# A change to a kernel

A Trainium2 kernel in Tile for eight cores. Each change is traced through the code before it is run; then its result is given, and at the end why.

## The inputs

From the reference program:

~~~python
kernel_name = 'mk_vit_tower_d1_tok_img1024_r4_361add'
~~~

The reference program's inputs, by name, type and shape, before any split over the cores:

~~~text
x: bfloat16 [16, 1, 1024, 256]
L0_tok_W1: bfloat16 [256, 128]
L0_tok_b1: bfloat16 [128]
L0_tok_W2: bfloat16 [128, 1]
L0_tok_b2: bfloat16 [1]
L0_attn_W_k: bfloat16 [256, 256]
L0_attn_W_v: bfloat16 [256, 256]
L0_attn_W_q: bfloat16 [256, 256]
L0_ffn_W1: bfloat16 [8, 1024, 256]
L0_ffn_b1: bfloat16 [8, 1024]
L0_ffn_W2: bfloat16 [8, 256, 1024]
L0_ffn_b2: bfloat16 [8, 256]
~~~

## The kernel

This version passes the check below.

~~~python
import concourse.bass as bass
import concourse.tile as tile
from concourse import mybir
from concourse.libnrt import PhysicalAddress, get_dma_mask_from_physical, logical_to_physical_core_id
from concourse.masks import make_identity
F32 = mybir.dt.float32
BF = mybir.dt.bfloat16
AF = mybir.ActivationFunctionType
OP = mybir.AluOpType
ET = mybir.EngineType
T = 16
D = 256
NH = 16
HW = 1024
def input_shard_spec():
    c = ("core_a", "core_b", "hbm")
    return {
        "x": (None, None, c, None),
        "L0_ffn_W1": (c, None, None),
        "L0_ffn_b1": (c, None),
        "L0_ffn_W2": (c, None, None),
        "L0_ffn_b2": (c, None),
    }
def kernel(tc, ins, outs):
    nc = tc.nc
    x = ins["x"]
    out = outs[0]
    PE, ACT, DVE, POOL = nc.tensor, nc.scalar, nc.vector, nc.gpsimd
    BATCHES = [(0, 2), (2, 4), (4, 6)] + [(u, u + 1) for u in range(6, T)]
    GROUPS = [(u, u + 2) for u in range(0, 8, 2)] + [(u, u + 1) for u in range(8, T)]
    from contextlib import ExitStack
    with ExitStack() as es:
        es.enter_context(nc.allow_low_precision(reason="bf16 state and activations"))
        cp = es.enter_context(tc.sbuf_pool(name="const", bufs=1))
        sp = es.enter_context(tc.sbuf_pool(name="state", bufs=2))
        wp = es.enter_context(tc.sbuf_pool(name="work", bufs=2))
        xs = cp.tile([128, T, D], BF, name="xs")
        xv = x[:, 0, :, :].rearrange("t b d -> b t d")
        wn = cp.tile([128, 3, 2, D], BF, name="wn")
        w1 = cp.tile([128, 8, D], BF, name="w1")
        w2 = cp.tile([128, 2, 1024], BF, name="w2")
        b1 = cp.tile([128, 8], BF, name="b1")
        b2 = cp.tile([128, D], BF, name="b2")
        def ldx(eng, i):
            eng.dma_start(out=xs[:, 4 * i:4 * i + 4, :], in_=xv[:, 4 * i:4 * i + 4, :])
        def ldw(eng, i):
            nm = ("L0_attn_W_k", "L0_attn_W_q", "L0_attn_W_v")[i]
            eng.dma_start(out=wn[:, i], in_=ins[nm][:, :].rearrange("(c p) d -> p c d", p=128))
        ident = cp.tile([128, 128], BF, name="ident")
        nident = cp.tile([128, 128], BF, name="nident")
        eps = cp.tile([128, 1], F32, name="eps")
        sel = cp.tile([128, 128], BF, name="sel")
        mhalf = cp.tile([128, 4], F32, name="mhalf")
        scr = cp.tile([128, 1], F32, name="scr")
        wT = cp.tile([128, 2, 3 * D], BF, name="wT")
        xT = cp.tile([128, 2, T * 128], BF, name="xT")
        cdiag = cp.tile([128, 128], BF, name="cdiag")
        coff = cp.tile([128, 128], BF, name="coff")
        dg = cp.tile([128, T, 128], BF, name="dg")
        ev = cp.tile([128, T], F32, name="ev")
        vr = cp.tile([128, T], F32, name="vr")
        sd = cp.tile([128, T], F32, name="sd")
        wr = cp.tile([128, 2, 3 * D], BF, name="wr")
        qs = cp.tile([128, T, D], BF, name="qs")
        kn = cp.tile([128, T, D], BF, name="kn")
        mr = cp.tile([128, 2 * D], BF, name="mr")
        mg = cp.tile([128, 2 * D], BF, name="mg")
        cg = cp.tile([128, D], BF, name="cg")
        mall = cp.tile([128, 8, 2 * D], BF, name="mall")
        call = cp.tile([128, 8, D], BF, name="call")
        ybuf = cp.tile([128, T, D], BF, name="ybuf")
        recv = [cp.tile([128, 7, t1 - t0, D], BF, name=f"recv{t0}") for (t0, t1) in BATCHES]
        hbuf = cp.tile([128, T, D], BF, name="hbuf")
        st = cp.tile([128, T, 6], F32, name="st")
        mv = cp.tile([128, T, 2], F32, name="mv")
        rs = cp.tile([128, T], F32, name="rs")
        ks = cp.tile([128, T, 32], F32, name="ks")
        st2 = cp.tile([128, T, 6], F32, name="st2")
        mv2 = cp.tile([128, T, 2], F32, name="mv2")
        ve2 = cp.tile([128, T], F32, name="ve2")
        rs2 = cp.tile([128, T], F32, name="rs2")
        w2T = cp.tile([128, 8, D], BF, name="w2T")
        kb = cp.tile([128, T, D], BF, name="kb")
        kr = cp.tile([128, T, 32], BF, name="kr")
        groups = [list(range(8))]
        es.enter_context(tc.manual_schedule(engines={ET.PE, ET.Activation, ET.DVE, ET.Pool}))
        POOL.memset(b2[:], 0.0)
        for i in range(2):
            nc.sync.dma_start(out=xs[:, 2 * i:2 * i + 2, :], in_=xv[:, 2 * i:2 * i + 2, :])
        ldw(nc.scalar, 0)
        ldx(nc.scalar, 1)
        ldw(nc.sync, 2)
        ldw(nc.sync, 1)
        ldx(nc.sync, 2)
        ldx(nc.sync, 3)
        nc.sync.dma_start(out=w2[:], in_=ins["L0_ffn_W2"][0].rearrange("(c p) o -> p c o", p=128))
        nc.sync.dma_start(out=w1[:], in_=ins["L0_ffn_W1"][0].rearrange("(c p) d -> p c d", p=128))
        nc.sync.dma_start(out=b1[:], in_=ins["L0_ffn_b1"][0].rearrange("(c p) -> p c", p=128))
        nc.sync.dma_start(out=b2[0:1, :], in_=ins["L0_ffn_b2"][:, :])
        DVE.memset(eps[:], 1e-5)
        ACT.activation(scr[:], eps[:], AF.Sqrt)
        make_identity(nc, ident[:])
        DVE.tensor_scalar(nident[:], ident[:], -1.0, None, OP.mult)
        POOL.memset(coff[:], -1.0 / D)
        DVE.tensor_tensor(cdiag[:], ident[:], coff[:], OP.add)
        POOL.memset(sel[:], 0.0)
        POOL.memset(sel[0:1, :], 1.0)
        POOL.memset(mhalf[:], -0.5)
        POOL.memset(cg[:], 0.0)
        def rstt(b):
            DVE.scalar_tensor_tensor(ks[:, 4 * b:4 * b + 4, :], sd[:, 4 * b:4 * b + 4].unsqueeze(2).broadcast_to([128, 4, 32]), 1e-6, ks[:, 4 * b:4 * b + 4, :], OP.mult, OP.add)
            DVE.tensor_tensor(ks[:, 4 * b:4 * b + 4, :], ks[:, 4 * b:4 * b + 4, :], sd[:, 4 * b:4 * b + 4].unsqueeze(2).broadcast_to([128, 4, 32]), OP.mult)
        def rstt_pool(b):
            k3 = ks[:, 4 * b:4 * b + 4, :]
            POOL.tensor_tensor(k3, k3, sd[:, 4 * b:4 * b + 4].unsqueeze(2).broadcast_to([128, 4, 32]), OP.mult)
            POOL.tensor_tensor(k3, k3, ev[:, 4 * b:4 * b + 4].unsqueeze(2).broadcast_to([128, 4, 32]), OP.add)
        def rrec(b, t0=0, t1=4):
            DVE.reciprocal(kr[:, 4 * b + t0:4 * b + t1, :].rearrange("p t n -> p (t n)"), ks[:, 4 * b + t0:4 * b + t1, :].rearrange("p t n -> p (t n)"))
        def knmul(b, t0=0, t1=4):
            n = t1 - t0
            DVE.tensor_tensor(
                kn[:, 4 * b + t0:4 * b + t1, :].rearrange("p t (c j n) -> p (t c) j n", c=2, j=8),
                kb[:, 4 * b + t0:4 * b + t1, :].rearrange("p t (c j n) -> p (t c) j n", c=2, j=8),
                kr[:, 4 * b + t0:4 * b + t1, :].rearrange("p t (c n) -> p (t c) n", c=2).unsqueeze(2).broadcast_to([128, 2 * n, 8, NH]),
                OP.mult)
        def diag(t, eng):
            if eng is POOL:
                POOL.tensor_tensor(dg[:, t, :], nident[:], vr[:, t:t + 1].broadcast_to([128, 128]), OP.mult)
            elif eng is ACT:
                ACT.activation(dg[:, t, :], nident[:], AF.Copy, scale=vr[:, t:t + 1])
            else:
                DVE.tensor_scalar(dg[:, t, :], nident[:], vr[:, t:t + 1], None, OP.mult)
        p1 = es.enter_context(tc.psum_pool(name="p1", bufs=1))
        def bank(name):
            return p1.tile([128, 512], F32, name=name)
        rot = {"a": 0, "b": 0}
        ROT = {"a": ("A0", "A1", "z"), "b": ("sqp", "qp", "pt", "dps0")}
        def rbank(r):
            rot[r] += 1
            return bank(ROT[r][(rot[r] - 1) % len(ROT[r])])
        def bfv(t):
            return t[:].bitcast(BF)
        if True:
            POOLSQ = (0, 1, 3, 5)
            ACTSQ = (2,)
            pks = {}
            sqs = {}
            wps = {}
            def wtr(m):
                wps[m] = bfv(rbank("a"))[:, 0:512].rearrange("p (a c b) -> p a c b", a=2, c=2)
                for kc in range(2):
                    for c in range(2):
                        PE.transpose(wps[m][:, kc, c, :], wn[:, m, c, kc * 128:(kc + 1) * 128], ident[:])
            def wcp(m, kc, eng):
                o_ = wr[:, kc, m * D:(m + 1) * D].rearrange("p (c j n) -> p c j n", c=2, j=8)
                i_ = wps[m][:, kc].rearrange("p c (n j) -> p c j n", j=8)
                (ACT.copy if eng is ACT else DVE.tensor_copy)(o_, i_)
            def wcen(m):
                p = rbank("b")[:].rearrange("p (a c) -> p a c", a=2)
                for kc in range(2):
                    for k2 in range(2):
                        PE.matmul(p[:, kc, :], (cdiag if k2 == kc else coff)[:], wr[:, k2, m * D:(m + 1) * D], start=k2 == 0, stop=k2 == 1)
                wps[m] = p
            def wfin(m):
                ACT.copy(wT[:, :, m * D:(m + 1) * D], wps[m])
            def m_trans0(nm, u):
                p = bfv(bank(nm)).rearrange("p (u c h i) -> p u c h i", u=2, c=2, h=2)
                for v in range(2):
                    for c in range(2):
                        for hc in range(2):
                            PE.transpose(p[:, v, c, hc, :], w2[:, hc, (2 * (u + v) + c) * 128:(2 * (u + v) + c + 1) * 128], ident[:])
                wps[10 + u] = p
            def m_tcopy(u, eng=None):
                v = u % 2
                (DVE.tensor_copy if eng is DVE else ACT.copy)(w2T[:, 2 * u:2 * u + 2, :].rearrange("p c (h o) -> p c h o", h=2), wps[10 + u - v][:, v])
            def stats(u):
                for t in (2 * u, 2 * u + 1):
                    DVE.bn_stats(st[:, t, :], xs[:, t, :])
            def aggr(u):
                for t in (2 * u, 2 * u + 1):
                    DVE.bn_aggr(mv[:, t, :], st[:, t, :])
            def vareps(a, b):
                DVE.tensor_scalar(vr[:, a:b], mv[:, a:b, 1], 1e-5, None, OP.add)
            def stdv(a, b):
                ACT.activation(sd[:, a:b], vr[:, a:b], AF.Sqrt)
            pts0 = {}
            def xtr(u):
                pts0[u] = bfv(rbank("a"))[:, 0:512].rearrange("p (a c b) -> p a c b", a=2, c=2)
                for i in range(2):
                    for kc in range(2):
                        PE.transpose(pts0[u][:, i, kc, :], xs[:, 2 * u + i, kc * 128:(kc + 1) * 128], ident[:])
            def xcp(u, eng):
                o_ = xT[:, :, 2 * u * 128:(2 * u + 2) * 128].rearrange("p k (i b) -> p i k b", i=2)
                (ACT.copy if eng is ACT else DVE.tensor_copy)(o_, pts0[u])
            def kproj(u):
                pk = rbank("b")[:].rearrange("p (a c) -> p a c", a=2)
                for i in range(2):
                    t = 2 * u + i
                    for kc in range(2):
                        PE.matmul(pk[:, i, :], xT[:, kc, t * 128:(t + 1) * 128], wT[:, kc, 0:D], start=kc == 0, stop=kc == 1)
                pks[u] = pk
            def kcopy(u):
                ACT.copy(kb[:, 2 * u:2 * u + 2, :], pks[u])
                sqs[u] = hbuf[:, 2 * u:2 * u + 2, :]
                kv = kb[:, 2 * u:2 * u + 2, :]
                if u in ACTSQ:
                    ACT.activation(sqs[u], pks[u], AF.Square)
                else:
                    if u in POOLSQ:
                        POOL.tensor_tensor(sqs[u], kv, kv, OP.mult)
            def dsq(u):
                kv = kb[:, 2 * u:2 * u + 2, :]
                DVE.tensor_tensor(sqs[u], kv, kv, OP.mult)
            kps = {}
            def kred(b):
                kp = rbank("a")[:, 0:128]
                for i in range(2):
                    sv = sqs[2 * b + i].rearrange("p t (c j n) -> p j t c n", c=2, j=8)
                    for j in range(8):
                        PE.matmul(kp[:, i * 64:(i + 1) * 64].rearrange("p (t c n) -> p t c n", t=2, c=2), ident[:], sv[:, j], start=j == 0 and i == 0, stop=j == 7, skip_group_check=True)
                kps[b] = kp
            def ksqrt(b):
                ACT.activation(ks[:, 4 * b:4 * b + 4, :].rearrange("p t n -> p (t n)"), kps[b], AF.Sqrt)
            warm = bank("dps1")
            def fill2(n):
                w = bank("A0")
                for i in range(n):
                    PE.matmul(w[:, 0:128], ident[:], nident[:], start=True, stop=True, skip_group_check=True)
            def fill(n):
                for i in range(n):
                    PE.matmul(warm[:, 0:128], ident[:], nident[:], start=True, stop=True, skip_group_check=True)
            fill(14)
            xtr(0)
            stats(0)
            xcp(0, DVE)
            wtr(0)
            wcp(0, 0, ACT)
            wcp(0, 1, DVE)
            xtr(1)
            fill(2)
            xcp(1, DVE)
            wcen(0)
            wfin(0)
            aggr(0)
            xtr(2)
            xcp(2, DVE)
            wtr(2)
            wcp(2, 0, ACT)
            wcp(2, 1, ACT)
            kproj(0)
            kcopy(0)
            stats(1)
            for u in range(1, 8):
                if u == 4:
                    aggr(2)
                    aggr(3)
                if u == 5:
                    aggr(4)
                    aggr(5)
                    vareps(4, 12)
                    DVE.tensor_scalar(ev[:, 4:12], vr[:, 4:12], 1e-6, None, OP.mult)
                if u + 2 < 8:
                    xtr(u + 2)
                    xcp(u + 2, DVE)
                if u == 2:
                    wtr(1)
                    aggr(1)
                    vareps(0, 4)
                if u == 3:
                    wcen(2)
                    wcp(1, 0, ACT)
                    wcp(1, 1, ACT)
                    stdv(0, 4)
                kproj(u)
                kcopy(u)
                if u == 3:
                    wfin(2)
                    kred(0)
                if u == 4:
                    ksqrt(0)
                    wcen(1)
                    stats(5)
                if u == 5:
                    wfin(1)
                    stdv(4, 12)
                    dsq(4)
                    rstt(0)
                    DVE.reciprocal(rs[:, 0:12], sd[:, 0:12])
                if u <= 3:
                    stats(u + 1)
                if u == 4:
                    for t in (1, 2, 3):
                        diag(t, POOL)
                if u == 6:
                    kred(1)
        S = [None, None]
        Q = {}
        dps = {}
        def bj(ap):
            return ap.rearrange("p (j n) -> p j n", j=8).unsqueeze(2).broadcast_to([128, 8, 8, NH])
        def v4(ap):
            return ap.rearrange("p (j i n) -> p j i n", j=8, i=8)
        def vproj(t):
            for h in range(2):
                if t in VSET[1:]:
                    d = dbank[h][:, (t - VSET[0]) * 128:(t - VSET[0] + 1) * 128]
                else:
                    dbank[h] = bank(f"dps{h}")
                    d = dbank[h][:, 0:128]
                for kc in range(2):
                    PE.matmul(d, xT[:, kc, t * 128:(t + 1) * 128], wT[:, kc, 2 * D + h * 128:2 * D + (h + 1) * 128], start=(kc == 0 and t not in VSET[1:]), stop=(kc == 1 and t == 0), skip_group_check=True)
                dps[t, h] = d
        VSET = (1, 2, 3)
        dbank = {}
        qp = {}
        def qproj(t):
            if t % 2 == 0:
                qp[t // 2] = bank("z" if t == 2 else "qp")
            p = qp[t // 2][:, (t % 2) * D:(t % 2 + 1) * D]
            for kc in range(2):
                PE.matmul(p, xT[:, kc, t * 128:(t + 1) * 128], wT[:, kc, D:2 * D], start=kc == 0, stop=kc == 1)
        def qcopy(t):
            p = qp[t // 2][:, (t % 2) * D:(t % 2 + 1) * D]
            if True:
                ACT.activation(qs[:, t, :], p, AF.Copy, scale=rs[:, t:t + 1])
        sqp = {}
        sls = {}
        def qred(t, h, j0=0, j1=8):
            if h == 0 and j0 == 0:
                sqp[t] = bank("qp" if t == T - 1 else "sqp")[:, 0:D]
            for j in range(j0, j1):
                PE.matmul(sqp[t][:, h * 128:(h + 1) * 128], ident[:], Q[t, h][:, j * 128:(j + 1) * 128], start=(h == 0 and j == 0), stop=j == 7, skip_group_check=True)
        def sqv(t):
            return sqp[t].rearrange("p (c i n) -> p c i n", c=2, i=8)
        def silu_a(t):
            sl = wp.tile([128, D], BF, name="sl")
            ACT.activation(sl[:].rearrange("p (c n i) -> p c i n", c=2, i=8), sqv(t), AF.Silu)
            sls[t] = [sl]
        def silu_b(t, eng=None):
            sc = wp.tile([128, D], BF, name="sc")
            (DVE.tensor_copy if eng is DVE else ACT.copy)(sc[:].rearrange("p (c n i) -> p c i n", c=2, i=8), sqv(t))
            sls[t].append(sc)
        def silu(t):
            silu_a(t)
            silu_b(t)
        os_ = {}
        def post_o(t):
            os_[t] = wp.tile([128, D], BF, name="o")
            DVE.tensor_tensor(os_[t][:], sls[t][0][:], sls[t][1][:], OP.mult)
        def post_h(t):
            DVE.tensor_tensor(hbuf[:, t, :], os_[t][:], xs[:, t, :], OP.add)
        def post_s(t):
            DVE.bn_stats(st2[:, t, :], hbuf[:, t, :])
        def post_a(t):
            DVE.bn_aggr(mv2[:, t, :], st2[:, t, :])
        def group_of(t):
            for (a, b) in GROUPS:
                if a <= t < b:
                    return a, b
        def post_v(t):
            a, b = group_of(t)
            if t == b - 1:
                DVE.tensor_scalar(ve2[:, a:b], mv2[:, a:b, 1], 1e-5, None, OP.add)
                power(a, b)
        def power(a, b):
            POOL.tensor_tensor(rs2[:, a:b], ve2[:, a:b], mhalf[:, 0:b - a], OP.pow)
        def power4(b):
            POOL.tensor_tensor(rs[:, 4 * b:4 * b + 4], vr[:, 4 * b:4 * b + 4], mhalf[:], OP.pow)
        hns = {}
        pts = {}
        hTs = {}
        zs = {}
        def hnorm(t, eng):
            hn = wp.tile([128, 128], BF, name="hn", bufs=4)
            if eng is POOL:
                POOL.tensor_tensor(hn[:], ident[:], rs2[:, t:t + 1].broadcast_to([128, 128]), OP.mult)
            elif eng is DVE:
                DVE.tensor_scalar(hn[:], ident[:], rs2[:, t:t + 1], None, OP.mult)
            else:
                ACT.activation(hn[:], ident[:], AF.Copy, scale=rs2[:, t:t + 1])
            hns[t] = hn
        def htrans(us, nm="pt"):
            pt = bank(nm)[:].rearrange("p (a k b) -> p a k b", a=2, k=2)
            for i, u in enumerate(us):
                for kc in range(2):
                    PE.matmul(pt[:, i, kc, :], hbuf[:, u, kc * 128:(kc + 1) * 128], hns[u][:], start=(i == 0 and kc == 0), stop=True, skip_group_check=True)
            pts[us[0]] = pt
        def hcopy(us, eng=None):
            n = len(us)
            hT = wp.tile([128, 2, 2, 128], BF, name="hT")
            (DVE.tensor_copy if eng is DVE else ACT.copy)(hT[:, 0:n], pts[us[0]][:, 0:n])
            for i, u in enumerate(us):
                hTs[u] = hT[:, i]
        def zpre(us, zb):
            n = len(us)
            PE.matmul(zb[:, 0:n * D], ident[:], hbuf[:, us[0]:us[0] + n, :].rearrange("p t d -> p (t d)"), start=True, stop=False, skip_group_check=True)
            for i, u in enumerate(us):
                PE.matmul(zb[:, i * D:(i + 1) * D], sel[:], call[:, u // 2, :], start=False, stop=False, skip_group_check=True)
        def zpost(u, z):
            for kc in range(2):
                PE.matmul(z, hTs[u][:, kc, :], mall[:, u // 2, kc * D:(kc + 1) * D], start=False, stop=kc == 1, skip_group_check=True)
        def zmm(us, nm="z"):
            zb = bank(nm)
            zpre(us, zb)
            for i, u in enumerate(us):
                zpost(u, zb[:, i * D:(i + 1) * D])
            zs[us[0]] = zb
        def ycopy(us, eng=None):
            n = len(us)
            (DVE.tensor_copy if eng is DVE else ACT.copy)(ybuf[:, us[0]:us[0] + n, :].rearrange("p t d -> p (t d)"), zs[us[0]][:, 0:n * D])
        rts = {}
        hcs = {}
        def rawt(u, nm):
            rts[u] = bfv(bank(nm))[:, 0:256].rearrange("p (k b) -> p k b", k=2)
            for kc in range(2):
                PE.transpose(rts[u][:, kc, :], hbuf[:, u, kc * 128:(kc + 1) * 128], ident[:])
        def rawcopy(u):
            hT = wp.tile([128, 2, 2, 128], BF, name="hT")
            ACT.copy(hT[:, 0], rts[u])
            hTs[u] = hT[:, 0]
        def rawpre(u, nm):
            zs[u] = bank(nm)
            zpre([u], zs[u])
        def rawhc(u):
            hcs[u] = wp.tile([128, D], F32, name="hc")
            ACT.copy(hcs[u][:], zs[u][:, 0:D])
        def rawpost(u):
            zpost(u, zs[u][:, D:2 * D])
        def rawy(u):
            DVE.scalar_tensor_tensor(ybuf[:, u, :], zs[u][:, D:2 * D], rs2[:, u:u + 1], hcs[u][:], OP.mult, OP.add)
        P = {}
        U = {}
        dd = {}
        A = {}
        def mulP(t, h):
            P[h] = wp.tile([128, HW], BF, name=f"P{h}", bufs=1)
            for c in range(2):
                r = slice(c * 512, (c + 1) * 512)
                k = kn[:, t, h * 128 + c * 64:h * 128 + (c + 1) * 64].rearrange("p (j n) -> p j n", j=4).unsqueeze(2).broadcast_to([128, 4, 8, NH])
                DVE.tensor_tensor(P[h][:, r].rearrange("p (j i n) -> p j i n", j=4, i=8), S[h][:, r].rearrange("p (j i n) -> p j i n", j=4, i=8), k, OP.mult)
        def red(t, h):
            for j in range(8):
                PE.matmul(dps[t, h], dg[:, t, :], P[h][:, j * 128:(j + 1) * 128], start=False, stop=j == 7, skip_group_check=True)
        def delta(t, h):
            dd[h] = wp.tile([128, 128], BF, name=f"d{h}")
            if t == 0:
                DVE.tensor_copy(dd[h][:], dps[t, h])
            else:
                ACT.copy(dd[h][:], dps[t, h])
        def mulU(t, h):
            U[h] = wp.tile([128, HW], BF, name=f"U{h}")
            DVE.tensor_tensor(
                v4(U[h][:]), dd[h][:].rearrange("p (i n) -> p i n", i=8).unsqueeze(1).broadcast_to([128, 8, 8, NH]),
                bj(kn[:, t, h * 128:(h + 1) * 128]), OP.mult)
        def addS():
            for c in range(2):
                A[0, c] = bank(f"A{c}")
                PE.matmul(A[0, c][:], ident[:], S[0][:, c * 512:(c + 1) * 512], start=True, stop=False)
        def addU():
            for c in range(2):
                PE.matmul(A[0, c][:], ident[:], U[0][:, c * 512:(c + 1) * 512], start=False, stop=True)
        def addV():
            A[1] = wp.tile([128, HW], BF, name="A1")
            DVE.tensor_tensor(A[1][:], S[1][:], U[1][:], OP.add)
        def tanh(t, h):
            Sn = sp.tile([128, HW], BF, name=f"S{h}", bufs=3)
            if t == 0:
                ACT.activation(Sn[:], U[h][:], AF.Tanh)
            elif h == 0:
                for c in range(2):
                    ACT.activation(Sn[:, c * 512:(c + 1) * 512], A[0, c][:], AF.Tanh)
            else:
                for c in range(2):
                    ACT.activation(Sn[:, c * 512:(c + 1) * 512], A[1][:, c * 512:(c + 1) * 512], AF.Tanh)
            S[h] = Ss[t, h] = Sn
        Ss = {}
        def mulQ(t, h, eng, j0=0, j1=8):
            if (t, h) not in Q:
                Q[t, h] = wp.tile([128, HW], BF, name=f"Q{h}", bufs=3)
            k = qs[:, t, h * 128 + j0 * 16:h * 128 + j1 * 16].rearrange("p (j n) -> p j n", n=NH).unsqueeze(2).broadcast_to([128, j1 - j0, 8, NH])
            r = slice(j0 * 128, j1 * 128)
            eng.tensor_tensor(Q[t, h][:, r].rearrange("p (j i n) -> p j i n", i=8, n=NH), Ss[t, h][:, r].rearrange("p (j i n) -> p j i n", i=8, n=NH), k, OP.mult)
        mp = {}
        def m_mm(hc, c0, c1):
            if hc not in mp:
                mp.setdefault("m", bank("z") if "m" not in mp else mp["m"])
                mp[hc] = mp["m"][:, hc * D:(hc + 1) * D]
            for c in range(c0, c1):
                PE.matmul(mp[hc], w1[:, c, hc * 128:(hc + 1) * 128], w2T[:, c, :], start=(c == 0 and hc == 0), stop=c == 7, skip_group_check=True)
        def m_copy():
            ACT.copy(mr[:], mp["m"][:])
        def m_cen():
            mp["c"] = bank("z")
            for kc in range(2):
                for k2 in range(2):
                    PE.matmul(mp["c"][:, kc * D:(kc + 1) * D], (cdiag if k2 == kc else coff)[:], mr[:, k2 * D:(k2 + 1) * D], start=k2 == 0, stop=k2 == 1)
        def m_fin():
            ACT.copy(mg[:], mp["c"][:])
        def m_bias(c0, c1):
            if c0 == 0:
                mp["b"] = bank("pt")[:, 0:D]
            for c in range(c0, c1):
                if c < 8:
                    PE.matmul(mp["b"], b1[:, c:c + 1].broadcast_to([128, 128]), w2T[:, c, :], start=c == 0, stop=False)
                else:
                    PE.matmul(mp["b"], sel[:], b2[:], start=False, stop=True)
        def m_bhi():
            ACT.copy(cg[0:1, :], mp["b"][0:1, :])
        with tc.collective(replica_groups=groups, shared_outs=[mall[:], call[:]] + [rv[:] for rv in recv], sems=3 + len(BATCHES)) as cc:
            def m_send(i):
                dst, src = ((mall, mg), (call, cg))[i]
                cc.remote_dma_broadcast_einops(dst[:], src[:], remote_sem=cc.sems[i], repeat="R p f -> S p R f")
                cc.wait_inc(cc.sems[i], 16, acquire=[dst[:]])
            def send(bi):
                t0, t1 = BATCHES[bi]
                sem = cc.sems[2 + bi]
                for arm in tc.SwitchCoreId([ET.Pool, ET.SP], n=256):
                    rank = arm.logical % 8
                    node = arm.node_id_4
                    base = arm.logical - rank
                    phys = [logical_to_physical_core_id(base + r, node) for r in range(8)]
                    if rank != 0:
                        dst = PhysicalAddress.from_phys(phys[0])
                        cc.remote_dma(
                            recv[bi][:, rank - 1], ybuf[:, t0:t1, :], remote_sem=sem,
                            pid=dst.pnc, routing_id=dst.rid, local_sem=cc.sems[2 + len(BATCHES)],
                            dma_engine_mask=get_dma_mask_from_physical(phys[rank], phys[0]))
                        if bi == len(BATCHES) - 1:
                            n = bin(get_dma_mask_from_physical(phys[rank], phys[0])).count("1")
                            cc.wait_inc(
                                cc.sems[2 + len(BATCHES)], n * len(BATCHES), acquire_for_writing=[ybuf[:]],
                                block_collective=True)
                    else:
                        ov = out[t0:t1].rearrange("t b d -> b t d")
                        nc.sync.dma_start(out=ov[0:128], in_=ybuf[:, t0:t1, :])
                        inc = sum(bin(get_dma_mask_from_physical(phys[r], phys[0])).count("1") for r in range(1, 8))
                        cc.wait_inc(sem, inc, acquire=[recv[bi][:]])
                        for t in range(t0, t1):
                            nc.sync.dma_start(out=out[t, 128:].rearrange("(r p) d -> p r d", p=128), in_=recv[bi][:, :, t - t0, :])
            done = [0]
            QDVE = ()
            QSPL = range(9, 14)
            def do_y(us, eng=None):
                ycopy(us, eng)
                sends(us)
            def sends(us):
                for u in us:
                    if u == BATCHES[done[0]][1] - 1:
                        send(done[0])
                        done[0] += 1
            def hstep(u):
                return u + 5 if u <= 7 else u + 4
            def m_all(f, *a):
                return lambda: f(*a)
            PRE_ACT = {
                1: [m_all(qcopy, 1), m_all(qcopy, 2)],
                2: [m_all(m_tcopy, 3)],
                3: [m_all(m_copy)],
                5: [m_all(m_fin)],
            }
            EARLY_ACT = {
                1: [m_all(qcopy, 3), m_all(m_tcopy, 2)],
                5: [m_all(m_bhi)],
            }
            EARLY_X1 = {
                2: [m_all(m_mm, 0, 0, 4)],
                3: [m_all(m_mm, 0, 4, 8), m_all(m_mm, 1, 4, 8)],
                4: [m_all(m_cen)],
                5: [m_all(m_bias, 4, 9)],
            }
            EARLY_X2 = {
                2: [m_all(m_mm, 1, 0, 4)],
                4: [m_all(m_bias, 0, 4)],
            }
            def stat1(t):
                DVE.bn_stats(st[:, t, :], xs[:, t, :])
            def stat_end():
                for u in (6, 7):
                    aggr(u)
                DVE.tensor_scalar(vr[:, 12:16], mv[:, 12:16, 1], 1e-5, None, OP.add)
            def sd3():
                DVE.tensor_tensor(sd[:, 12:16], vr[:, 12:16], rs[:, 12:16], OP.mult)
            EXTRA = {
                1: [m_all(m_tcopy, 0, DVE), m_all(m_tcopy, 1, DVE), m_all(rrec, 1, 0, 2)],
                2: [m_all(rrec, 1, 2, 4), m_all(stat1, 12), m_all(stat1, 13)],
                3: [m_all(knmul, 1)],
                4: [m_all(stat1, 14), m_all(stat1, 15), m_all(stat_end)],
                5: [m_all(rrec, 2, 0, 2)],
                6: [m_all(rrec, 2, 2, 4), m_all(sd3)],
                7: [m_all(knmul, 2), m_all(rstt, 3)],
                8: [m_all(rrec, 3)],
                9: [m_all(knmul, 3)],
            }
            ADIAG = {4: 11, 7: 12, 8: 13, 9: 14, 10: 15}
            dsq(6)
            vproj(0)
            qproj(0)
            ksqrt(1)
            rrec(0, 0, 1)
            dsq(7)
            rstt_pool(1)
            qcopy(0)
            kred(2)
            kred(3)
            ksqrt(2)
            ksqrt(3)
            qproj(1)
            rrec(0, 1, 4)
            knmul(0, 0, 1)
            rstt_pool(2)
            for t in range(4, 11):
                diag(t, POOL)
            m_trans0("sqp", 0)
            m_trans0("pt", 2)
            for u in VSET:
                vproj(u)
            qproj(2)
            qproj(3)
            for t in range(T):
                last = t == T - 1
                hns_t, hcs_t, zs_t = [[u for u in range(T) if hstep(u) == t - d] for d in (0, 1, 2)]
                if t > 0:
                    mulP(t, 0)
                    red(t, 0)
                if t >= 3:
                    post_s(t - 3)
                if hcs_t:
                    htrans(hcs_t)
                if zs_t:
                    for i, u in enumerate(zs_t):
                        zpost(u, zs[zs_t[0]][:, i * D:(i + 1) * D])
                if 3 <= t and not last:
                    qproj(t + 1)
                for f in EARLY_X1.get(t, ()):
                    f()
                if t > 0:
                    mulP(t, 1)
                    red(t, 1)
                    addS()
                for f in EARLY_X2.get(t, ()):
                    f()
                if t == 0:
                    ACT.activation(scr[:], eps[:], AF.Silu)
                delta(t, 0)
                if t >= 2:
                    silu(t - 2)
                if hcs_t:
                    hcopy(hcs_t)
                for u in hns_t:
                    hnorm(u, ACT)
                for f in PRE_ACT.get(t, ()):
                    f()
                delta(t, 1)
                if zs_t:
                    ycopy(zs_t)
                    if not last:
                        sends(zs_t)
                if 3 <= t and not last:
                    qcopy(t + 1)
                if t - 1 in QSPL:
                    mulQ(t - 1, 1, DVE, 7, 8)
                for f in EXTRA.get(t, ()):
                    f()
                mulU(t, 0)
                if t >= 3:
                    post_a(t - 3)
                if t >= 2:
                    post_o(t - 2)
                if t >= 3:
                    post_v(t - 3)
                if last:
                    sends(zs_t)
                    hnorm(12, POOL)
                    mulQ(14, 1, POOL, 0, 4)
                    mulQ(14, 1, DVE, 4, 8)
                mulU(t, 1)
                if t >= 2:
                    post_h(t - 2)
                if t > 0:
                    addU()
                    addV()
                if t == 0:
                    knmul(0, 1, 4)
                for f in EARLY_ACT.get(t, ()):
                    f()
                if t in ADIAG:
                    diag(ADIAG[t], ACT)
                tanh(t, 0)
                if last:
                    zmm(hcs_t)
                    ycopy(hcs_t)
                    htrans([11, 12])
                    pts[12] = pts[11][:, 1:2]
                    hcopy([11])
                tanh(t, 1)
                if t in (5, 6):
                    m_send(t - 5)
                if t == 4:
                    power4(3)
                if not last:
                    mulQ(t, 0, POOL)
                    if t in QSPL:
                        mulQ(t, 1, POOL, 0, 7)
                    elif t not in QDVE and t != 14:
                        mulQ(t, 1, POOL)
                if t + 1 < T and t + 1 not in VSET:
                    vproj(t + 1)
                if t == 0:
                    pass
                if 1 <= t and not last:
                    qred(t - 1, 0)
                    qred(t - 1, 1)
                if hcs_t and not last:
                    zs[hcs_t[0]] = bank("z")
                    zpre(hcs_t, zs[hcs_t[0]])
            def post_o_direct(t):
                os_[t] = wp.tile([128, D], BF, name="o")
                DVE.tensor_tensor(
                    os_[t][:].rearrange("p (c n i) -> p c i n", c=2, i=8),
                    sls[t][0][:].rearrange("p (c n i) -> p c i n", c=2, i=8), sqv(t), OP.mult)
            qred(14, 0)
            mulQ(15, 0, DVE, 0, 4)
            mulQ(15, 0, POOL, 4, 8)
            sends([10])
            zs[11] = bank("dps0")
            zpre([11], zs[11])
            zpost(11, zs[11][:, 0:D])
            qred(14, 1)
            post_s(13)
            hcopy([12], DVE)
            post_a(13)
            ycopy([11])
            silu_a(14)
            mulQ(15, 1, DVE, 0, 4)
            post_v(13)
            mulQ(15, 1, DVE, 4, 8)
            sends([11])
            zs[12] = bank("dps1")
            zpre([12], zs[12])
            zpost(12, zs[12][:, 0:D])
            rawt(13, "A1")
            do_y([12])
            rawcopy(13)
            qred(15, 0)
            qred(15, 1)
            rawpre(13, "A0")
            rawpost(13)
            post_o_direct(14)
            post_h(14)
            rawt(14, "pt")
            rawpre(14, "z")
            post_s(14)
            silu_a(15)
            rawhc(13)
            rawcopy(14)
            rawpost(14)
            rawhc(14)
            post_a(14)
            post_v(14)
            post_o_direct(15)
            rawy(13)
            sends([13])
            post_h(15)
            rawt(15, "A1")
            rawpre(15, "dps0")
            post_s(15)
            rawcopy(15)
            rawpost(15)
            rawhc(15)
            post_a(15)
            post_v(15)
            rawy(14)
            sends([14])
            rawy(15)
            sends([15])
~~~

## The check

Each version is built for the chip and then run in the instruction-level simulator with its race detector on. The run must end, and the outputs must be finite and agree with the reference within bounds. A version can fail by a data race, a semaphore race, a deadlock, NaN or inf, wrong values, a read of memory that it has not written, or a refusal by the build. The simulator fills memory that was never written with NaN and refuses most reads of bytes that still belong to an earlier tile. Tile gives a tile its slot at its first write; tiles of one tag take their slots in the order in which the code first writes them, while other ready work may be reordered; a deadlock over slots is found when the kernel is built.

## Change 1, to the kernel above

~~~diff
--- before.py
+++ after.py
@@ -481,12 +481,12 @@
             r = slice(j0 * 128, j1 * 128)
             eng.tensor_tensor(Q[t, h][:, r].rearrange("p (j i n) -> p j i n", i=8, n=NH), Ss[t, h][:, r].rearrange("p (j i n) -> p j i n", i=8, n=NH), k, OP.mult)
         mp = {}
-        def m_mm(hc, c0, c1):
+        def m_mm(hc, cs):
             if hc not in mp:
                 mp.setdefault("m", bank("z") if "m" not in mp else mp["m"])
                 mp[hc] = mp["m"][:, hc * D:(hc + 1) * D]
-            for c in range(c0, c1):
-                PE.matmul(mp[hc], w1[:, c, hc * 128:(hc + 1) * 128], w2T[:, c, :], start=(c == 0 and hc == 0), stop=c == 7, skip_group_check=True)
+            for c in cs:
+                PE.matmul(mp[hc], w1[:, c, hc * 128:(hc + 1) * 128], w2T[:, c, :], start=(c == 4 and hc == 0), stop=c == 3, skip_group_check=True)
         def m_copy():
             ACT.copy(mr[:], mp["m"][:])
         def m_cen():
@@ -554,22 +554,22 @@
                 return lambda: f(*a)
             PRE_ACT = {
                 1: [m_all(qcopy, 1), m_all(qcopy, 2)],
-                2: [m_all(m_tcopy, 3)],
+                2: [m_all(m_tcopy, 0)],
                 3: [m_all(m_copy)],
                 5: [m_all(m_fin)],
             }
             EARLY_ACT = {
                 1: [m_all(qcopy, 3), m_all(m_tcopy, 2)],
+                2: [m_all(m_tcopy, 3), m_all(m_tcopy, 1)],
                 5: [m_all(m_bhi)],
             }
             EARLY_X1 = {
-                2: [m_all(m_mm, 0, 0, 4)],
-                3: [m_all(m_mm, 0, 4, 8), m_all(m_mm, 1, 4, 8)],
+                3: [m_all(m_mm, 0, (6, 7, 2, 3)), m_all(m_mm, 1, (6, 7, 2, 3))],
                 4: [m_all(m_cen)],
                 5: [m_all(m_bias, 4, 9)],
             }
             EARLY_X2 = {
-                2: [m_all(m_mm, 1, 0, 4)],
+                2: [m_all(m_mm, 0, (4, 5, 0, 1)), m_all(m_mm, 1, (4, 5, 0, 1))],
                 4: [m_all(m_bias, 0, 4)],
             }
             def stat1(t):
@@ -581,8 +581,8 @@
             def sd3():
                 DVE.tensor_tensor(sd[:, 12:16], vr[:, 12:16], rs[:, 12:16], OP.mult)
             EXTRA = {
-                1: [m_all(m_tcopy, 0, DVE), m_all(m_tcopy, 1, DVE), m_all(rrec, 1, 0, 2)],
-                2: [m_all(rrec, 1, 2, 4), m_all(stat1, 12), m_all(stat1, 13)],
+                1: [m_all(rrec, 1, 0, 2), m_all(stat1, 12)],
+                2: [m_all(rrec, 1, 2, 4), m_all(stat1, 13)],
                 3: [m_all(knmul, 1)],
                 4: [m_all(stat1, 14), m_all(stat1, 15), m_all(stat_end)],
                 5: [m_all(rrec, 2, 0, 2)],
~~~

### Trace

1. The diff, hunk by hunk.
 - `m_mm` takes a chunk tuple `cs`; start moves to `c == 4 and hc == 0` and stop to `c == 3`. It touches PSUM bank z and reads w1 and w2T.
 - `PRE_ACT[2]` runs `m_tcopy(0)` instead of `m_tcopy(3)`. `EARLY_ACT` gains entry 2: `m_tcopy(3)`, then `m_tcopy(1)`.
 - `EARLY_X1[2]` goes, and `EARLY_X1[3]` uses chunks 6, 7, 2, 3 for both halves. `EARLY_X2[2]` uses chunks 4, 5, 0, 1 for both halves.
 - `EXTRA[1]` loses the two DVE copies `m_tcopy(0, DVE)` and `m_tcopy(1, DVE)` and gains `stat1(12)`; `EXTRA[2]` loses that `stat1(12)`.

2. Does the new start flag accumulate correctly? The first matmul in z is hc=0, c=4 with start. It clears the bits of the 2 KiB bank and overwrites columns 0-255. The other chunks of hc=0 (5, 0, 1, then 6, 7, 2, 3) add. For hc=1, c=4 runs without start onto columns 256-511, whose bits are clear, so it overwrites, as the Trainium skill's PSUM page states for `first_mm` on the first group only. All eight chunks occur once per half. The flags close.

3. Bank z at t=2: its previous tile is `qp[1]`, made by `bank("z" if t == 2 else "qp")` and holding q for steps 2 and 3. Its readers are `qcopy(2)` in `PRE_ACT[1]` and `qcopy(3)` in `EARLY_ACT[1]`, both issued on ACT before step 2. The new z tile is first written in `EARLY_X2[2]`, so that slot is free in order.

4. `stat1(12)` writes `st[:, 12, :]` on DVE from xs one step earlier. Its consumer `stat_end` still runs at t=4 through `aggr(6)`. Each token's statistics are written once; the move is harmless.

5. Who writes each w2T chunk before its read? `m_tcopy(u)` writes chunks 2u and 2u+1. At t=1, `EARLY_ACT[1]` writes 4 and 5. At t=2 the loop body is ordered `for f in EARLY_X2.get(t, ()):`, then `delta(t, 0)`, `silu(t - 2)`, and then `for f in PRE_ACT.get(t, ()):`. So `m_mm(0, (4, 5, 0, 1))` is written before `m_tcopy(0)`, the only writer of chunks 0 and 1. Tile derives dependencies in code order, so this read has no producer and the later copy becomes a write after read. Bytes of w2T chunks 0 and 1 would be read while never written, which the simulator fills with NaN. That is a fault, if a run is reached. Chunks 6, 7, 2, 3 at t=3 are written in `EARLY_ACT[2]` first, so those reads are fine.

6. Where do the transposed W2 blocks wait until copied? `m_trans0("sqp", 0)` puts blocks u=0 and u=1 in bank sqp; `m_trans0("pt", 2)` puts u=2 and u=3 in pt. The pool is `tc.psum_pool(name="p1", bufs=1)`, so each name has one slot. The names in use are A0, A1, z, sqp, qp, pt, dps0 and dps1: eight banks, each of 512 fp32, filling PSUM. A second tile of sqp therefore needs the first one's release.

7. For pt: the next tile of that name is written by `m_bias(0, 4)` at t=4. The readers `m_tcopy(2)` at t=1 and `m_tcopy(3)` at t=2 come well before. That bank closes.

8. For sqp: the next tile is made in `qred`, by `sqp[t] = bank("qp" if t == T - 1 else "sqp")[:, 0:D]`. The end of the loop body runs it under `if 1 <= t and not last:`, so at t=1 it is `qred(0, 0)`. Before the change, both readers of the old tile stood in `EXTRA[1]` on DVE, earlier in the same trip. After it, they are `m_tcopy(0)` in `PRE_ACT[2]` and `m_tcopy(1)` in `EARLY_ACT[2]`, both on ACT in the following trip.

9. Does anything let `qred(0, 0)` proceed before those copies? Its first matmul is the first write of the new sqp tile and takes the slot. The old tile's release depends on all its accessors, including the two copies at t=2. The kernel sets `tc.manual_schedule(engines={ET.PE, ET.Activation, ET.DVE, ET.Pool})`, so PE and ACT keep the written order.

10. The order by hand. PE: ..., `qred(0, 0)`, `qred(0, 1)` at the end of t=1, then `red(2, 0)`, `red(2, 1)` at t=2. ACT at t=2: `delta(2, 0)`, which copies `dps[2, 0]` after `red(2, 0)`; then `silu(0)`, which reads `sqp[0]`; then `m_tcopy(0)`; then later `m_tcopy(3)` and `m_tcopy(1)`.
 - `qred(0, 0)` waits for the slot, hence for `m_tcopy(0)` and `m_tcopy(1)`.
 - `m_tcopy(0)` stands behind `silu(0)` on ACT.
 - `silu(0)` needs the result of `qred(0, 0)`.
 The cycle closes with three edges. A second one runs through `delta(2, 0)` and `red(2, 0)`, which is behind `qred(0, 0)` on PE.

11. Could another slot break it? `bufs=1` gives sqp one slot, and step 6 leaves no ninth bank. No reordering of other ready work helps either, because `silu(0)` truly consumes what `qred(0, 0)` writes and the copies follow it on the same queue.

12. Weighing. Two faults are found: the unwritten read of w2T chunks 0 and 1 (step 5), and the slot cycle on sqp (step 10). The cycle is certain on every schedule and is met when slots are assigned at build, before any simulated read could meet NaN. The forecast is that the build stops on a deadlock over the sqp bank; the unwritten read would be the next failure behind it.

Verdict before the run: it deadlocks (chance of passing: 2 in 100).

### Result

The version deadlocked.

~~~text
concourse.bass_interp.DeadlockException: Deadlock detected!
Tile sqp_593 (needed by I-594, InstMatmult from kernel.py::332) is waiting for a slot of tag 'sqp' (without tag= or offset=, a tile's tag is its name) of pool 'p1' (bufs=1); all of that tag's slots are held by sqp_484.
If the tiles on a line above must be live at the same time, raise bufs= for their tag or give some of them another tag.
Core 0, ins I-595, InstMatmult from kernel.py::332 deadlocked waiting for instruction I-594, InstMatmult from kernel.py::332 to start in instruction I-595
Core 0, ins I-596, InstMatmult from kernel.py::332 deadlocked waiting for instruction I-595, InstMatmult from kernel.py::332 to start in instruction I-596
Core 0, ins I-603, InstMatmult from kernel.py::332 deadlocked waiting for instruction I-601, InstMatmult from kernels/tile_own_1
~~~

## Trying a fix

Step 10 found this fault: `sqp_593`, needed by I-594, is the tile of `qred(0, 0)`, and `sqp_484` is the transpose tile whose copies stand behind `silu(0)`. The repair tried here is to drain sqp within t=1 and also cure step 5's unwritten read.

~~~diff
--- before.py
+++ after.py
@@ -560,15 +560,15 @@
             }
             EARLY_ACT = {
-                1: [m_all(qcopy, 3), m_all(m_tcopy, 2)],
-                2: [m_all(m_tcopy, 3), m_all(m_tcopy, 1)],
+                1: [m_all(qcopy, 3), m_all(m_tcopy, 2), m_all(m_tcopy, 3)],
+                2: [m_all(m_tcopy, 1)],
                 5: [m_all(m_bhi)],
             }
             EARLY_X1 = {
-                3: [m_all(m_mm, 0, (6, 7, 2, 3)), m_all(m_mm, 1, (6, 7, 2, 3))],
+                3: [m_all(m_mm, 0, (0, 1, 2, 3)), m_all(m_mm, 1, (0, 1, 2, 3))],
                 4: [m_all(m_cen)],
                 5: [m_all(m_bias, 4, 9)],
             }
             EARLY_X2 = {
-                2: [m_all(m_mm, 0, (4, 5, 0, 1)), m_all(m_mm, 1, (4, 5, 0, 1))],
+                2: [m_all(m_mm, 0, (4, 5, 6, 7)), m_all(m_mm, 1, (4, 5, 6, 7))],
                 4: [m_all(m_bias, 0, 4)],
             }
@@ -611,6 +611,6 @@
             for t in range(4, 11):
                 diag(t, POOL)
-            m_trans0("sqp", 0)
-            m_trans0("pt", 2)
+            m_trans0("sqp", 2)
+            m_trans0("pt", 0)
             for u in VSET:
                 vproj(u)
~~~

Both readers of the sqp transpose tile now stand on ACT at t=1, before `qred(0, 0)`. The pt tile is read at t=2, before `m_bias` takes pt at t=4. Chunks 4 to 7 are written before their matmuls at t=2, and 0 to 3 before theirs at t=3. Start stays on chunk 4 and stop on chunk 3, and no bank is added. The remaining risk is an unseen ordering edge on ACT, which looks small. Chance of passing: 93 in 100.

The patched version passed the check.

The run confirms that swapping the block pairs between the two banks and moving `m_tcopy(3)` to t=1 clears the build, and that the outputs hold; the patched version was not run on a chip. The patch cures the fault. All four copies stay on ACT and four chunks per half stay at t=2. Given up are the placement of `m_tcopy(3)` at t=2 and the change's chunk order. No hunk was tested alone.

## Why change 1 failed

The rule, from the code and the message: pool `p1` has `bufs=1`, so a second `sqp` tile waits until every accessor of the first is done. In the kernel before the change, both readers of the transpose tile stood in `EXTRA[1]`, ahead of `qred(0, 0)`, and needed nothing from it.

For the read of step 5 the rule is code order: a read written before its producer does not wait for it.

On a chip. The build stops while the instructions are being ordered, so no program exists and nothing reaches a chip.

The trace in hindsight. Steps 6 and 8 to 10 decided it: the single slot, the moved readers, and the three edges through `silu(0)`.

The second fault, of step 5, follows from the code, but no run shows it. The patched version does not have it: its t=2 calls take chunks 4 to 7, whose copies stand at t=1, and its t=3 calls take chunks 0 to 3, after the copies of t=2.

To carry over. When the readers of a single-buffered PSUM tile move to a later trip or another queue, find the next tile of the same tag and check that no reader waits, through data or through the order of any queue, for the first write of that next tile. When a producer copy moves, also check that it is still written in code before its first consumer.
